# A change to a kernel

A Trainium2 kernel in raw Bass. Each change is traced through the code before it is run; then its result is given, and at the end why.

## The inputs

The reference program's inputs, by name, type and shape:

~~~text
x: float32 [16, 128, 128]
fside_Bx1x1024x16_0: float32 [16, 1, 128, 16]
cond_1024: float32 [16, 128]
L0_cond_W: float32 [128, 128]
L0_cond_fc_bias: float32 [128]
L0_ffn_W1: float32 [512, 128]
L0_ffn_b1: float32 [512]
L0_ffn_W2: float32 [128, 512]
L0_ffn_b2: float32 [128]
L1_cond_Wxz: float32 [128, 128]
L1_cond_bxz: float32 [128]
L1_cond_Whz: float32 [128, 128]
L1_cond_bhz: float32 [128]
L1_cond_Wxr: float32 [128, 128]
L1_cond_bxr: float32 [128]
L1_cond_Whr: float32 [128, 128]
L1_cond_bhr: float32 [128]
L1_cond_Wxh: float32 [128, 128]
L1_cond_bxh: float32 [128]
L1_cond_Whh: float32 [128, 128]
L1_cond_bhh: float32 [128]
L1_cond_Whq: float32 [128, 128]
L1_cond_bhq: float32 [128]
L1_ffn_router_w: float32 [32, 128]
L1_ffn_router_b: float32 [32]
L1_ffn_weights1: float32 [32, 128, 32]
L1_ffn_bias1: float32 [32, 32]
L1_ffn_weights2: float32 [32, 32, 128]
L1_ffn_bias2: float32 [32, 128]
~~~

## The kernel

This version passes the check below. Parts that the changes do not touch are left out, as marked.

~~~python
from contextlib import ExitStack
import numpy as np
import concourse.bass as bass
from concourse import mybir
F32 = mybir.dt.float32
BF16 = mybir.dt.bfloat16
F16 = mybir.dt.float16
U32 = mybir.dt.uint32
ALU = mybir.AluOpType
ACT = mybir.ActivationFunctionType
AX = mybir.AxisListType
B, T, C = 16, 128, 128
R = 16
FF = 4 * C
NF = FF // C
E, HE = 32, 32
NE = E * HE // 128
STEPS = 16
K = T // STEPS
N = STEPS * B
EPS = 1e-5
HIDDEN_AT = [6 + c for c in range(8)]
LAST_HIDDEN_AT = [4, 5, 6, 7, 9, 10, 11, 12]
PRE_GROUPS = [range(0, 4), range(4, 8), range(8, 12), range(12, 14), range(14, 16)]
LOW_RANK_SCALE = 1.0 / (C * R)
KEEP_WARM = 6
OFF = 1e30
V_FC, V_COND, V_B1, V_B2, V_BHQ = 0, 1, 1 + B, 1 + B + NF, 2 + B + NF
NV = V_BHQ + 1
WXR, WXZ, WXH, WHR, WHZ, WHH, WHQ = range(7)
GATES = 3
def cols(k, n=N):
    return slice(k * n, (k + 1) * n)
def build(nc, xT, xsT, vT, early, vectors, ffn, gru, gate_bias, consts, expand, router,
          w1, w2, bias1, bias2, outT):
    ctx = ExitStack()
    with ctx:
        def sb(name, shape, dt=F32):
            return ctx.enter_context(nc.sbuf_tensor(name, shape, dt))
        def bank(name):
            return ctx.enter_context(nc.psum_tensor(name, [128, 512], F32))
        def sem(name):
            return ctx.enter_context(nc.semaphore(name))
# ... lines 44 to 48 left out
        ffn_sb = sb("ffn_sb", [128, 2, FF])
        gru_sb = sb("gru_sb", [128, 7, C])
        gb_sb = sb("gb_sb", [3, 2, GATES, C])
        const_sb = sb("const_sb", [128, 128 + E + 3])
        expand_sb = sb("expand_sb", [E, NE * 128])
        router_sb = sb("router_sb", [128, 2, E])
        b1_sb = sb("b1_sb", [NE, 128])
        w1_sb = sb("w1_sb", [128, NE * 128])
        w2_sb = sb("w2_sb", [128, NE, C])
        b2_sb = sb("b2_sb", [E, C])
        weff = sb("weff", [128, B, C])
        seq_bias = sb("seq_bias", [128, B])
        pre = sb("pre", [128, 3, 4, T])
        g = sb("g", [128, T * B])
        g_hi = sb("g_hi", [128, T * B], F16)
        g_lo = sb("g_lo", [128, T * B], F16)
        ones = sb("ones", [128, 128])
        ones3 = sb("ones3", [3, N], BF16)
        asum = sb("asum", [128, 2])
        gam = sb("gam", [128, 2])
        thr = sb("thr", [128, 2])
# ... lines 70 to 74 left out
        gres = sb("gres", [3, 2, GATES * C])
        gpart = sb("gpart", [3, 2, GATES * C], BF16)
        gpick = sb("gpick", [3, 4, GATES * C], BF16)
        gbias3 = sb("gbias3", [3, GATES * C], BF16)
        gru_hi = sb("gru_hi", [128, WHQ, C], F16)
        gru_lo = sb("gru_lo", [128, WHQ, C], F16)
        w1_hi = sb("w1_hi", [128, NE * 128], F16)
# ... lines 82 to 84 left out
        router_hi = sb("router_hi", [128, E], F16)
        router_lo = sb("router_lo", [128, E], F16)
        ident = sb("ident", [128, 128], BF16)
        expand_off = sb("expand_off", [E + 3, NE * 128], BF16)
        b1res = sb("b1res", [NE, 2, 128])
        b1part = sb("b1part", [NE, 3, 128], BF16)
        b2res = sb("b2res", [E, 2, C])
        b2part = sb("b2part", [E, 3, C], BF16)
        x1 = sb("x1", [128, T * B])
        x1_hi = sb("x1_hi", [128, N], F16)
        x1_lo = sb("x1_lo", [128, N], F16)
# ... lines 96 to 101 left out
        lg = sb("lg", [128, 2, E])
        top = sb("top", [128, 2, 8])
        idx = sb("idx", [128, 2, 8], U32)
        pen = sb("pen", [128, 2, E], BF16)
        penT = sb("penT", [E + 3, N], BF16)
        maskT = sb("maskT", [E, N], BF16)
        res = sb("res", [128, 2, N])
        y_last_hi = sb("y_last_hi", [128, 2, 128], F16)
        y_last_lo = sb("y_last_lo", [128, 2, 128], F16)
        lg_last = sb("lg_last", [128, 2, E])
        top_last = sb("top_last", [128, 2, 8])
        idx_last = sb("idx_last", [128, 2, 8], U32)
        pen_last = sb("pen_last", [128, 2, E], BF16)
        penT_last = sb("penT_last", [E + 3, 2, 128], BF16)
        maskT_last = sb("maskT_last", [E, 2, 128], BF16)
        hid_last_hi = sb("hid_last_hi", [128, 2, NE, 128], F16)
        hid_last_lo = sb("hid_last_lo", [128, 2, NE, 128], F16)
        r_sb = sb("r_sb", [128, 2, B])
# ... lines 120 to 130 left out
        F_bank = [bank("F0"), bank("F1")]
        O_bank = bank("O")
# ... lines 133 to 135 left out
        maskT_ps = L_bank[:, 320:320 + N // 2].bitcast(BF16)
# ... lines 137 to 141 left out
            ("v_in", "early_in", "vec_in", "ffn_in", "gru_in", "xs_in"))
        gb_in, const_in, expand_in, router_in, w1_in, w2_in, b1_in, b2_in = (sem(n) for n in
            ("gb_in", "const_in", "expand_in", "router_in", "w1_in", "w2_in", "b1_in", "b2_in"))
        ones_set, pen_ones = sem("ones_set"), sem("pen_ones")
        vv_mm, weff_made, pre_mm, pre_made, g_made = (sem(n) for n in
            ("vv_mm", "weff_made", "pre_mm", "pre_made", "g_made"))
        bias_made, asum_made, gamma_mm, thr_step, below_made, wq_made = (sem(n) for n in
            ("bias_made", "asum_made", "gamma_mm", "thr_step", "below_made", "wq_made"))
        gb_step, b1_step, b1_rows, b2_step, ident_made, expand_made = (sem(n) for n in
            ("gb_step", "b1_step", "b1_rows", "b2_step", "ident_made", "expand_made"))
# ... lines 152 to 161 left out
        turn_mm, pens_turned, masks_made = sem("turn_mm"), sem("pens_turned"), sem("masks_made")
# ... lines 163 to 172 left out
        last_pen, last_turn_mm, last_masks, last_hid_mm, last_hi, last_lo, last_out_mm, last_res, last_sent = (
            sem("last_" + n) for n in ("pen", "turn_mm", "masks", "hid_mm", "hi", "lo", "out_mm", "res", "sent"))
        block = ctx.enter_context(nc.Block())
        def hist_col(par, t):
            if t < 0:
                par, t = 1 - par, STEPS - 1
            return hist[:, par, t * B:(t + 1) * B]
        @block.sync
        def _(sp):
            sp.dma_start(v_sb[:, 0:4, :], vT[:, 0:4, :]).then_inc(v_first_in, 16)
            sp.dma_start(v_sb[:, 4:B, :], vT[:, 4:B, :]).then_inc(v_in, 16)
            for i in range(4):
                sp.dma_start(x_sb[:, 4 * i:4 * i + 4, :], xT[:, 4 * i:4 * i + 4, :]).then_inc(x_in[i], 16)
            sp.dma_start(router_sb[:], router).then_inc(router_in, 16)
            sp.dma_start(w2_sb[:], w2).then_inc(w2_in, 16)
            sp.dma_start(b2_sb[:], bias2).then_inc(b2_in, 16)
            sp.dma_start(b1_sb[:], bias1).then_inc(b1_in, 16)
            sp.dma_start(xs_sb[:], xsT).then_inc(xs_in, 16)
            sp.wait_ge(b1_step, 5)
            for i in range(3):
                sp.dma_start(expand_off[E + i:E + i + 1, :].rearrange("o (c n) -> o c n", c=NE),
                             b1part[:, i, :]).then_inc(b1_rows, 16)
            for f in range(K - 1):
                sp.wait_ge(res_made, f + 1)
                sp.dma_start(outT[:, cols(f)], res[:, f % 2, :]).then_inc(out_sent, 16)
                sp.wait_ge(out_sent, 16 * f + 16)
            for h in range(2):
                sp.wait_ge(last_res, h + 1)
                sp.dma_start(outT[:, (K - 1) * N + h * 128:(K - 1) * N + (h + 1) * 128],
                             res[:, (K - 1) % 2, h * 128:(h + 1) * 128]).then_inc(last_sent, 16)
            sp.wait_ge(last_sent, 32)
        @block.gpsimd
        def _(pool):
            pool.dma_start(gb_sb[:], gate_bias).then_inc(gb_in, 16)
            pool.dma_start(const_sb[:], consts).then_inc(const_in, 16)
            nc.gpsimd.memset(ones[:], 1.0).then_inc(ones_set, 1)
            nc.gpsimd.memset(ones3[:], 1.0).then_inc(ones_set, 1)
            pool.wait_ge(gb_in, 16)
            pool.wait_ge(const_in, 16)
            flat = gb_sb[:].rearrange("p s g c -> p s (g c)")
            pick = const_sb[:, 128 + E:128 + E + 3]
            t_t, t_s = nc.gpsimd.tensor_tensor, nc.gpsimd.tensor_scalar
            t_t(gsum[:], flat[:, 0, :], flat[:, 1, :], ALU.add).then_inc(gb_step, 1)
            pool.wait_ge(gb_step, 1)
            t_s(gpart[:, 0, :], gsum[:], 0.0, None, ALU.add).then_inc(gb_step, 1)
            pool.wait_ge(gb_step, 2)
            t_t(gres[:, 0, :], gsum[:], gpart[:, 0, :], ALU.subtract).then_inc(gb_step, 1)
            pool.wait_ge(gb_step, 3)
            t_s(gpart[:, 1, :], gres[:, 0, :], 0.0, None, ALU.add).then_inc(gb_step, 1)
            pool.wait_ge(gb_step, 4)
            t_t(gres[:, 1, :], gres[:, 0, :], gpart[:, 1, :], ALU.subtract).then_inc(gb_step, 1)
            t_s(gpick[:, 0, :], gpart[:, 0, :], pick[0:3, 0:1], None, ALU.mult).then_inc(gb_step, 1)
            t_s(gpick[:, 1, :], gpart[:, 1, :], pick[0:3, 1:2], None, ALU.mult).then_inc(gb_step, 1)
            pool.wait_ge(gb_step, 7)
            t_s(gpick[:, 2, :], gres[:, 1, :], pick[0:3, 2:3], None, ALU.mult).then_inc(gb_step, 1)
            t_t(gpick[:, 3, :], gpick[:, 0, :], gpick[:, 1, :], ALU.add).then_inc(gb_step, 1)
            pool.wait_ge(gb_step, 9)
            t_t(gbias3[:], gpick[:, 2, :], gpick[:, 3, :], ALU.add).then_inc(gb_step, 1)
            pool.wait_ge(g_hi_made, 1)
            nc.gpsimd.tensor_tensor(g_lo[:, cols(1)], g[:, cols(1)], g_hi[:, cols(1)],
                                    ALU.subtract).then_inc(g_lo_made, 2)
        @block.scalar
        def _(act):
            act.dma_start(wt_sb[:], early).then_inc(early_in, 16)
            act.dma_start(vec[:], vectors).then_inc(vec_in, 16)
            act.dma_start(ffn_sb[:], ffn).then_inc(ffn_in, 16)
            act.dma_start(gru_sb[:], gru).then_inc(gru_in, 16)
            act.dma_start(expand_sb[:], expand).then_inc(expand_in, 16)
            act.dma_start(w1_sb[:], w1).then_inc(w1_in, 16)
            def ffn_relu_full(n, j):
                act.wait_ge(ffn_hid_mm, n * NF + j + 1)
                if n == 0 and j >= 2:
                    act.wait_ge(ffn0_out, j - 1)
                if n > 0 and j >= 2:
                    act.wait_ge(ffn_lo, (n - 1) * NF + j - 1)
                nc.scalar.activation(hid[:, j % 2, :], F_bank[j % 2][:, 0:N], ACT.Relu,
                                     bias=vec[:, V_B1 + j:V_B1 + j + 1]).then_inc(ffn_relu, 1)
            def ffn_relu_high(n, j):
                act.wait_ge(ffn_hid_mm, n * NF + j + 1)
                nc.scalar.activation(hid_hi[:, j, :], F_bank[j % 2][:, 0:N], ACT.Relu,
                                     bias=vec[:, V_B1 + j:V_B1 + j + 1]).then_inc(ffn_hi, 1)
            def y_high(q):
                act.wait_ge(whq_mm, q + 1)
                nc.scalar.activation(y_hi[:], L_bank[:, 0:N], ACT.Identity,
                                     bias=vec[:, V_BHQ:V_BHQ + 1]).then_inc(y_hi_made, 1)
            def turned_penalties(q):
                act.wait_ge(turn_mm, q + 1)
                nc.scalar.copy(penT[0:E, :], maskT_ps[0:E, :]).then_inc(pens_turned, 1)
            def turned_masks(q):
                nc.scalar.activation(maskT[:], maskT_ps[0:E, :], ACT.Identity, bias=1.0).then_inc(masks_made, 1)
            def expert_high(q, c):
                act.wait_ge(exp_hid_mm, q * NE + c + 1)
                if c >= 4:
                    act.wait_ge(exp_out_mm, q * NE + c - 3)
                nc.scalar.activation(hid_hi[:, c % 4, :], F_bank[c % 2][:, 0:N], ACT.Relu).then_inc(exp_hi, 1)
            def x1_high(n):
                act.wait_ge(x1_made, n + 1)
                nc.scalar.copy(x1_hi[:], x1[:, cols(n)]).then_inc(x1_hi_made, 1)
            def g_high(n):
                nc.scalar.copy(g_hi[:, cols(n)], g[:, cols(n)]).then_inc(g_hi_made, 1)
            def weight_high(t):
                if 5 <= t < 9:
                    act.wait_ge(w1_in, 16)
                    at = cols(t - 5)
                    nc.scalar.copy(w1_hi[:, at], w1_sb[:, at]).then_inc(w1_hi_made, 1)
                if 9 <= t < 13:
                    act.wait_ge(w2_in, 16)
                    at = slice(2 * (t - 9), 2 * (t - 9) + 2)
                    nc.scalar.copy(w2_hi[:, at, :], w2_sb[:, at, :]).then_inc(w2_hi_made, 1)
            def expander(i):
                act.wait_ge(expand_in, 16)
                nc.scalar.mul(expand_off[0:E, cols(i)], expand_sb[:, cols(i)], OFF).then_inc(expand_made, 1)
            def last_y_high(h):
                act.wait_ge(last_y_mm, h + 1)
                nc.scalar.activation(y_last_hi[:, h, :], L_bank[:, 0:128], ACT.Identity,
                                     bias=vec[:, V_BHQ:V_BHQ + 1]).then_inc(last_y_hi, 1)
            def last_turned(h):
                act.wait_ge(last_turn_mm, h + 1)
                nc.scalar.copy(penT_last[0:E, h, :], maskT_ps[0:E, 0:128]).then_inc(last_masks, 1)
                nc.scalar.activation(maskT_last[:, h, :], maskT_ps[0:E, 0:128], ACT.Identity,
                                     bias=1.0).then_inc(last_masks, 1)
            def last_relu(h, c):
                act.wait_ge(last_hid_mm, h * NE + c + 2)
                nc.scalar.activation(hid_last_hi[:, h, c:c + 2, :],
                                     last_hid_bank[c // 2][:, 0:256].rearrange("p (c n) -> p c n", c=2),
                                     ACT.Relu).then_inc(last_hi, 1)
            for i, seqs in enumerate(PRE_GROUPS):
                act.wait_ge(pre_made, i + 1)
                nc.scalar.activation(g[:].rearrange("p (t b) -> p b t", b=B)[:, seqs.start:seqs.stop, :],
                                     pre[:, i % 3, 0:len(seqs), :], ACT.Gelu).then_inc(g_made, 1)
            for j in range(NF):
                ffn_relu_full(0, j)
            for k in range(K):
                par, experts, feed, last = k % 2, k > 0, k < K - 1, k == K - 1
                hidden_at = LAST_HIDDEN_AT if last else HIDDEN_AT
                for t in range(STEPS):
                    p, step = t % 2, k * STEPS + t
                    act.wait_ge(r_mm, step + 1)
                    nc.scalar.activation(r_sb[:, p, :], R_bank[par][:, t * B:(t + 1) * B],
                                         ACT.Sigmoid).then_inc(r_made, 1)
# ... lines 313 to 354 left out
        def _(dve):
            def x1_evacuate(n):
                dve.wait_ge(ffn_out_mm, n)
                nc.vector.scalar_tensor_tensor(out=x1[:, cols(n)], in0=O_bank[:, 0:N], scalar=vec[:, V_B2:V_B2 + 1],
                                               in1=xs_sb[:, cols(n)], op0=ALU.add, op1=ALU.add).then_inc(x1_made, 1)
            def x1_evacuate_first():
                dve.wait_ge(ffn0_out, NF)
                nc.vector.scalar_tensor_tensor(
                    out=x1[:, cols(0)].rearrange("p (t b) -> p t b", b=B),
                    in0=O_bank[:, 0:N].rearrange("p (t b) -> p t b", b=B),
                    scalar=vec[:, V_B2:V_B2 + 1],
                    in1=x_sb[:, :, cols(0, STEPS)].rearrange("p b t -> p t b"),
                    op0=ALU.add, op1=ALU.add).then_inc(x1_made, 1)
            def x1_low(n, half):
                dve.wait_ge(x1_hi_made, n)
                at = slice(half * 128, half * 128 + 128)
                nc.vector.tensor_tensor(x1_lo[:, at], x1[:, n * N + half * 128:n * N + half * 128 + 128],
                                        x1_hi[:, at], ALU.subtract).then_inc(x1_lo_made, 1)
            def g_low(n, half):
                dve.wait_ge(g_hi_made, n)
                at = slice(n * N + half * 128, n * N + half * 128 + 128)
                nc.vector.tensor_tensor(g_lo[:, at], g[:, at], g_hi[:, at], ALU.subtract).then_inc(g_lo_made, 1)
            def ffn_low(n, j):
                dve.wait_ge(ffn_relu, n * NF + j + 1)
                nc.vector.tensor_tensor(hid_lo[:, j, :], hid[:, j % 2, :], hid_hi[:, j, :],
                                        ALU.subtract).then_inc(ffn_lo, 1)
            def y_low(q):
                dve.wait_ge(y_hi_made, q + 1)
                nc.vector.scalar_tensor_tensor(out=y_lo[:], in0=L_bank[:, 0:N], scalar=vec[:, V_BHQ:V_BHQ + 1],
                                               in1=y_hi[:], op0=ALU.add, op1=ALU.subtract).then_inc(y_lo_made, 1)
            def logits(q):
                dve.wait_ge(logit_mm, q + 1)
                nc.vector.tensor_tensor(
                    lg[:], L_bank[:, N:N + 2 * E].rearrange("p (i e) -> p i e", i=2),
                    router_sb[:, 1:2, :].broadcast_to([128, 2, E]), ALU.add).then_inc(logits_made, 1)
            def best_logit(q):
                dve.wait_ge(logits_made, q + 1)
                for i in range(2):
                    nc.vector.max(top[:, i, :], lg[:, i, :]).then_inc(top_made, 1)
            def best_expert(q):
                dve.wait_ge(top_made, 2 * q + 2)
                for i in range(2):
                    nc.vector.max_index(idx[:, i, :], top[:, i, :], lg[:, i, :]).then_inc(idx_made, 1)
            def penalties(q):
                dve.wait_ge(idx_made, 2 * q + 2)
                for i in range(2):
                    nc.vector.tensor_scalar(pen[:, i, :], const_sb[:, 128:128 + E], idx[:, i, 0:1], 1.0,
                                            ALU.is_equal, ALU.subtract).then_inc(pen_made, 1)
            def expert_low(q, c):
                dve.wait_ge(exp_hi, q * NE + c + 1)
                nc.vector.scalar_tensor_tensor(out=hid_lo[:, c % 4, :], in0=F_bank[c % 2][:, 0:N], scalar=0.0,
                                               in1=hid_hi[:, c % 4, :], op0=ALU.max,
                                               op1=ALU.subtract).then_inc(exp_lo, 1)
            def finish(q):
                dve.wait_ge(exp_out_mm, q * NE + NE)
                if q >= 2:
                    dve.wait_ge(out_sent, 16 * (q - 1))
                nc.vector.scalar_tensor_tensor(out=res[:, q % 2, :], in0=O_bank[:, 0:N], scalar=0.0,
                                               in1=x1[:, cols(q)], op0=ALU.max,
                                               op1=ALU.add).then_inc(res_made, 1)
            def last_y_low(h):
                dve.wait_ge(last_y_hi, h + 1)
                nc.vector.scalar_tensor_tensor(out=y_last_lo[:, h, :], in0=L_bank[:, 0:128],
                                               scalar=vec[:, V_BHQ:V_BHQ + 1], in1=y_last_hi[:, h, :],
                                               op0=ALU.add, op1=ALU.subtract).then_inc(last_y_lo, 1)
            def last_best_logit(h):
                dve.wait_ge(last_logit_mm, h + 1)
                nc.vector.tensor_tensor(lg_last[:, h, :], L_bank[:, N:N + E], router_sb[:, 1, :],
                                        ALU.add).then_inc(last_logits, 1)
                dve.wait_ge(last_logits, h + 1)
                nc.vector.max(top_last[:, h, :], lg_last[:, h, :]).then_inc(last_top, 1)
            def last_best_expert(h):
                dve.wait_ge(last_top, h + 1)
                nc.vector.max_index(idx_last[:, h, :], top_last[:, h, :], lg_last[:, h, :]).then_inc(last_idx, 1)
                dve.wait_ge(last_idx, h + 1)
                nc.vector.tensor_scalar(pen_last[:, h, :], const_sb[:, 128:128 + E], idx_last[:, h, 0:1], 1.0,
                                        ALU.is_equal, ALU.subtract).then_inc(last_pen, 1)
            def last_low(h, c):
                dve.wait_ge(last_hi, (h * NE + c) // 2 + 1)
                nc.vector.scalar_tensor_tensor(
                    out=hid_last_lo[:, h, c:c + 2, :],
                    in0=last_hid_bank[c // 2][:, 0:256].rearrange("p (c n) -> p c n", c=2), scalar=0.0,
                    in1=hid_last_hi[:, h, c:c + 2, :], op0=ALU.max, op1=ALU.subtract).then_inc(last_lo, 1)
            def last_finish(h):
                dve.wait_ge(last_out_mm, h + 1)
                if h == 0:
                    dve.wait_ge(out_sent, (K - 2) * 16)
                half = slice(h * 128, (h + 1) * 128)
                nc.vector.scalar_tensor_tensor(
                    out=res[:, (K - 1) % 2, half], in0=last_out_bank[h][:, 0:128], scalar=0.0,
                    in1=x1[:, (K - 1) * N + h * 128:(K - 1) * N + (h + 1) * 128],
                    op0=ALU.max, op1=ALU.add).then_inc(last_res, 1)
            nc.vector.memset(penT[E:E + 3, :], 1.0).then_inc(pen_ones, 1)
            nc.vector.memset(penT_last[E:E + 3, :, :], 1.0).then_inc(pen_ones, 1)
            dve.wait_ge(vec_in, 16)
            nc.vector.tensor_scalar(seq_bias[:], vec[:, V_COND:V_COND + B], vec[:, V_FC:V_FC + 1], None,
                                    ALU.add).then_inc(bias_made, 1)
            h0 = vec[:, V_COND:V_COND + B]
            nc.vector.tensor_copy(hist[:, 1, (STEPS - 1) * B:N], h0).then_inc(h_made, 1)
            nc.vector.tensor_copy(m_p[:, 0, 0, :], h0).then_inc(m_hi, 1)
            dve.wait_ge(m_hi, 1)
            nc.vector.tensor_tensor(m_p[:, 0, 1, :], h0, m_p[:, 0, 0, :], ALU.subtract).then_inc(m_lo, 1)
            def effective_weights(i):
                dve.wait_ge(vv_mm, i + 1)
                nc.vector.scalar_tensor_tensor(
                    out=weff[:, 4 * i:4 * i + 4, :],
                    in0=vv_bank[i][:].rearrange("p (b c) -> p b c", b=4), scalar=LOW_RANK_SCALE,
                    in1=wt_sb[:].rearrange("p (o c) -> p o c", o=1).broadcast_to([128, 4, C]),
                    op0=ALU.mult, op1=ALU.add).then_inc(weff_made, 1)
            def pre_activations(i):
                dve.wait_ge(pre_mm, i + 1)
                if i >= 3:
                    dve.wait_ge(g_made, i - 2)
                seqs, n = PRE_GROUPS[i], len(PRE_GROUPS[i])
                nc.vector.tensor_tensor(
                    pre[:, i % 3, 0:n, :], pre_bank[i][:, 0:n * T].rearrange("p (b t) -> p b t", b=n),
                    seq_bias[:, seqs.start:seqs.stop].rearrange("p (b o) -> p b o", o=1).broadcast_to([128, n, T]),
                    ALU.add).then_inc(pre_made, 1)
            def below_threshold(w):
                nc.vector.tensor_scalar(below[:, w, :], ffn_sb[:, w, :], nthr[:, w:w + 1], None,
                                        ALU.is_lt).then_inc(below_made, 1)
            def ternary(w):
                dve.wait_ge(below_made, w + 1)
                nc.vector.scalar_tensor_tensor(out=wq[:, w, :], in0=ffn_sb[:, w, :], scalar=thr[:, w:w + 1],
                                               in1=below[:, w, :], op0=ALU.is_gt,
                                               op1=ALU.subtract).then_inc(wq_made, 1)
# ... lines 481 to 507 left out
            dve.wait_ge(gru_hi_made, 1)
            nc.vector.tensor_tensor(gru_lo[:], gru_sb[:, 0:WHQ, :], gru_hi[:], ALU.subtract).then_inc(gru_lo_made, 1)
            dve.wait_ge(g_made, len(PRE_GROUPS))
            nc.vector.tensor_copy(g_hi[:, cols(1)], g[:, cols(1)]).then_inc(g_hi_made, 1)
            x1_evacuate_first()
            def first_early(t):
# ... lines 514 to 516 left out
                if t == 2:
                    dve.wait_ge(router_hi_made, 1)
                    nc.vector.tensor_tensor(router_lo[:], router_sb[:, 0, :], router_hi[:],
                                            ALU.subtract).then_inc(router_lo_made, 1)
                if t == 3:
                    nc.vector.tensor_copy(ident[:], const_sb[:, 0:128]).then_inc(ident_made, 1)
                if t == 4:
                    dve.wait_ge(b2_in, 16)
                    nc.vector.tensor_copy(b2part[:, 0, :], b2_sb[:]).then_inc(b2_step, 1)
                if t == 5:
                    dve.wait_ge(b2_step, 1)
                    nc.vector.tensor_tensor(b2res[:, 0, :], b2_sb[:], b2part[:, 0, :], ALU.subtract).then_inc(b2_step, 1)
                if t == 8:
                    dve.wait_ge(b2_step, 2)
                    nc.vector.tensor_copy(b2part[:, 1, :], b2res[:, 0, :]).then_inc(b2_step, 1)
                if t == 11:
                    dve.wait_ge(b2_step, 3)
                    nc.vector.tensor_tensor(b2res[:, 1, :], b2res[:, 0, :], b2part[:, 1, :], ALU.subtract).then_inc(b2_step, 1)
                if t == 12:
                    dve.wait_ge(b2_step, 4)
                    nc.vector.tensor_copy(b2part[:, 2, :], b2res[:, 1, :]).then_inc(b2_step, 1)
                if t == 13:
                    dve.wait_ge(b1_step, 1)
                    nc.vector.tensor_tensor(b1res[:, 0, :], b1_sb[:], b1part[:, 0, :], ALU.subtract).then_inc(b1_step, 1)
                if t == 14:
                    dve.wait_ge(b1_step, 2)
# ... lines 543 to 640 left out
        def _(pe):
            mm = nc.tensor.matmul
            def three(out, w_hi, w_lo, a_hi, a_lo, stop, start=False):
                mm(out, w_lo, a_hi, start=start, stop=False)
                mm(out, w_hi, a_hi, start=False, stop=False)
                return mm(out, w_hi, a_lo, start=False, stop=stop)
            def ffn_hidden(n, j):
                if j == 0:
                    pe.wait_ge(g_lo_made, 2 * n)
                if j >= 2:
                    pe.wait_ge(ffn_relu, n * NF + j - 1)
                w = wq16[:, 0, j * 128:(j + 1) * 128]
                mm(F_bank[j % 2][:, 0:N], w, g_hi[:, cols(n)], start=True, stop=False)
                mm(F_bank[j % 2][:, 0:N], w, g_lo[:, cols(n)], start=False, stop=True).then_inc(ffn_hid_mm, 1)
            def ffn_out(n, j):
                w = wq16[:, 1, j * 128:(j + 1) * 128]
                if j == 0 and n >= 3:
                    pe.wait_ge(res_made, n - 2)
                pe.wait_ge(ffn_lo, (n - 1) * NF + j + 1)
                mm(O_bank[:, 0:N], w, hid_hi[:, j, :], start=(j == 0), stop=False)
                i = mm(O_bank[:, 0:N], w, hid_lo[:, j, :], start=False, stop=(j == NF - 1))
                if j == NF - 1:
                    i.then_inc(ffn_out_mm, 1)
            def projection(par, gate):
                return [R_bank[par][:, 0:N], ZH_bank[par][:, 0:N], ZH_bank[par][:, N:2 * N]][gate]
            def project_bias(par, gate):
                mm(projection(par, gate), gbias3[:, gate * C:(gate + 1) * C], ones3[:], start=(gate < 2), stop=False,
                   skip_group_check=True)
            def project_first(gate):
                mm(projection(0, gate), gru_sb[:, WXR + gate, :], x1[:, cols(0)], start=False, stop=False,
                   skip_group_check=True)
            def project(n, gate, part):
                w, a = [(gru_lo, x1_hi), (gru_hi, x1_hi), (gru_hi, x1_lo)][part]
                mm(projection(n % 2, gate), w[:, WXR + gate, :], a[:], start=False, stop=False,
                   skip_group_check=True)
            def whq(q, half):
                at = slice(half * (N // 2), (half + 1) * (N // 2))
                i = mm(L_bank[:, at], gru_sb[:, WHQ, :], hist[:, q % 2, at], start=True, stop=True)
                if half == 1:
                    i.then_inc(whq_mm, 1)
            def router_logits(q):
                pe.wait_ge(y_lo_made, q + 1)
                for i in range(2):
                    out, tok = L_bank[:, N + i * E:N + (i + 1) * E], slice(i * 128, (i + 1) * 128)
                    mm(out, y_lo[:, tok], router_hi[:], start=True, stop=False)
                    mm(out, y_hi[:, tok], router_hi[:], start=False, stop=False)
                    ins = mm(out, y_hi[:, tok], router_lo[:], start=False, stop=True)
                ins.then_inc(logit_mm, 1)
            def turn_masks(q):
                pe.wait_ge(pen_made, 2 * q + 2)
                for i in range(2):
                    ins = nc.tensor.transpose(maskT_ps[0:E, i * 128:(i + 1) * 128], pen[:, i, :], ident[:])
                ins.then_inc(turn_mm, 1)
            def expert_hidden(q, c):
                if c >= 2:
                    pe.wait_ge(exp_lo, q * NE + c - 1)
                block_c = slice(c * 128, (c + 1) * 128)
                three(F_bank[c % 2][:, 0:N], w1_hi[:, block_c], w1_lo[:, block_c], y_hi[:], y_lo[:], False, start=True)
            def expert_offset(q, c):
                if c == 0:
                    pe.wait_ge(pens_turned, q + 1)
                block_c = slice(c * 128, (c + 1) * 128)
                mm(F_bank[c % 2][:, 0:N], expand_off[:, block_c], penT[:], start=False,
                   stop=True).then_inc(exp_hid_mm, 1)
            def expert_bias2(q):
                pe.wait_ge(masks_made, q + 1)
                if q < K - 2:
                    pe.wait_ge(x1_made, q + 3)
                for i in range(3):
                    mm(O_bank[:, 0:N], b2part[:, i, :], maskT[:], start=(i == 0), stop=False)
            def expert_out(q, c):
                pe.wait_ge(exp_lo, q * NE + c + 1)
                three(O_bank[:, 0:N], w2_hi[:, c, :], w2_lo[:, c, :], hid_hi[:, c % 4, :], hid_lo[:, c % 4, :],
                      c == NE - 1).then_inc(exp_out_mm, 1)
            def last_whq(h):
                mm(L_bank[:, 0:128], gru_sb[:, WHQ, :], hist[:, (K - 1) % 2, h * 128:(h + 1) * 128],
                   start=True, stop=True).then_inc(last_y_mm, 1)
            def last_router_logits(h):
                pe.wait_ge(last_y_lo, h + 1)
                out = L_bank[:, N:N + E]
                mm(out, y_last_lo[:, h, :], router_hi[:], start=True, stop=False)
                mm(out, y_last_hi[:, h, :], router_hi[:], start=False, stop=False)
                mm(out, y_last_hi[:, h, :], router_lo[:], start=False, stop=True).then_inc(last_logit_mm, 1)
            def last_turn_masks(h):
                pe.wait_ge(last_pen, h + 1)
                nc.tensor.transpose(maskT_ps[0:E, 0:128], pen_last[:, h, :], ident[:]).then_inc(last_turn_mm, 1)
            def last_hidden(h, c):
                if h == 1 and c % 2 == 0:
                    pe.wait_ge(last_lo, c // 2 + 1)
                out = last_hid_bank[c // 2][:, (c % 2) * 128:(c % 2 + 1) * 128]
                block_c = slice(c * 128, (c + 1) * 128)
                three(out, w1_hi[:, block_c], w1_lo[:, block_c], y_last_hi[:, h, :], y_last_lo[:, h, :],
                      False, start=True)
                if c == 0:
                    pe.wait_ge(last_masks, 2 * h + 2)
                mm(out, expand_off[:, block_c], penT_last[:, h, :], start=False, stop=True).then_inc(last_hid_mm, 1)
            def last_out(h, c):
                out = last_out_bank[h][:, 0:128]
                if c == 0:
                    for i in range(3):
                        mm(out, b2part[:, i, :], maskT_last[:, h, :], start=(i == 0), stop=False)
                if c % 2 == 0:
                    pe.wait_ge(last_lo, (h * NE + c) // 2 + 1)
                ins = three(out, w2_hi[:, c, :], w2_lo[:, c, :], hid_last_hi[:, h, c, :],
                            hid_last_lo[:, h, c, :], c == NE - 1)
                if c == NE - 1:
                    ins.then_inc(last_out_mm, 1)
            def product(out, gate, part, low=False):
                if not low:
                    mm(out, gru_lo[:, WHR + gate, :], part, start=False, stop=False, skip_group_check=True)
                return mm(out, gru_hi[:, WHR + gate, :], part, start=False, stop=low, skip_group_check=True)
            def low_rank(i):
                for b in range(4 * i, 4 * i + 4):
                    ins = mm(vv_bank[i][:, (b % 4) * C:(b % 4 + 1) * C], v_sb[:, b, :], v_sb[:, b, :],
                             start=True, stop=True)
                ins.then_inc(vv_mm, 1)
            def pre_product(i):
                seqs = PRE_GROUPS[i]
                pe.wait_ge(weff_made, seqs.start // 4 + 1)
                pe.wait_ge(x_in[seqs.start // 4], 16)
                for j, b in enumerate(seqs):
                    ins = mm(pre_bank[i][:, j * T:(j + 1) * T], weff[:, b, :], x_sb[:, b, :],
                             start=True, stop=True)
                ins.then_inc(pre_mm, 1)
# ... lines 765 to 779 left out
            def first_hidden(j):
                if j >= 2:
                    pe.wait_ge(ffn_relu, j - 1)
                mm(F_bank[j % 2][:, 0:N], wq[:, 0, j * 128:(j + 1) * 128], g[:, cols(0)],
                   start=True, stop=True).then_inc(ffn_hid_mm, 1)
            def first_out(j):
                pe.wait_ge(ffn_relu, j + 1)
                mm(O_bank[:, 0:N], wq[:, 1, j * 128:(j + 1) * 128], hid[:, j % 2, :],
                   start=(j == 0), stop=(j == NF - 1)).then_inc(ffn0_out, 1)
# ... lines 789 to 904 left out
def kernel(x, fside_Bx1x1024x16_0, cond_1024, L0_cond_W, L0_cond_fc_bias, L0_ffn_W1, L0_ffn_b1,
# ... lines 906 to 915 left out
    arrays = {
# ... lines 917 to 923 left out
                                          L1_cond_Whz, L1_cond_Whh, L1_cond_Whq)], 1),
        "gate_bias": np.stack([np.stack([np.stack([a(L1_cond_bxr), a(L1_cond_bxz), a(L1_cond_bxh)]),
                                         np.stack([a(L1_cond_bhr), a(L1_cond_bhz), a(L1_cond_bhh)])])] * 3),
        "consts": np.concatenate([np.eye(128, dtype=f32), np.tile(np.arange(E, dtype=f32), (128, 1)),
                                  np.eye(128, 3, dtype=f32)], 1),
        "expand": np.repeat(np.eye(E, dtype=f32), HE, axis=1),
        "router": np.stack([a(L1_ffn_router_w).T, np.stack([a(L1_ffn_router_b)] * 128)], 1),
# ... lines 931 to 937 left out
    args = [nc.dram_tensor(n, v.shape, mybir.dt.from_np(v.dtype), kind="ExternalInput").ap()
            for n, v in arrays.items()]
    out = nc.dram_tensor("outT", (C, T * B), F32, kind="ExternalOutput").ap()
# ... lines 941 to 944 left out
~~~

## The check

Each version is built for the chip and then run in the instruction-level simulator with its race detector on. The run must end, and the outputs must be finite and agree with the reference within bounds. A version can fail by a data race, a semaphore race, a deadlock, NaN or inf, wrong values, a read of memory that it has not written, or a refusal by the build. The simulator fills memory that was never written with NaN and refuses most reads of bytes that still belong to an earlier tile.

## Change 1, to the kernel above

~~~diff
--- before.py
+++ after.py
@@ -24,7 +24,9 @@
 PRE_GROUPS = [range(0, 4), range(4, 8), range(8, 12), range(12, 14), range(14, 16)]
 LOW_RANK_SCALE = 1.0 / (C * R)
 KEEP_WARM = 6
+PEN_ROWS, BIAS_ROWS, MASK_ROWS = slice(0, E), slice(E, E + 3), slice(2 * E, 3 * E)
 OFF = 1e30
+NZ = 7
 V_FC, V_COND, V_B1, V_B2, V_BHQ = 0, 1, 1 + B, 1 + B + NF, 2 + B + NF
 NV = V_BHQ + 1
 WXR, WXZ, WXH, WHR, WHZ, WHH, WHQ = range(7)
@@ -49,13 +51,13 @@
         ffn_sb = sb("ffn_sb", [128, 2, FF])
         gru_sb = sb("gru_sb", [128, 7, C])
         gb_sb = sb("gb_sb", [3, 2, GATES, C])
-        const_sb = sb("const_sb", [128, 128 + E + 3])
+        const_sb = sb("const_sb", [128, 128 + 2 * E + 3])
         expand_sb = sb("expand_sb", [E, NE * 128])
         router_sb = sb("router_sb", [128, 2, E])
         b1_sb = sb("b1_sb", [NE, 128])
         w1_sb = sb("w1_sb", [128, NE * 128])
         w2_sb = sb("w2_sb", [128, NE, C])
-        b2_sb = sb("b2_sb", [E, C])
+        b2_sb = sb("b2_sb", [128, C])
         weff = sb("weff", [128, B, C])
         seq_bias = sb("seq_bias", [128, B])
         pre = sb("pre", [128, 3, 4, T])
@@ -63,7 +65,7 @@
         g_hi = sb("g_hi", [128, T * B], F16)
         g_lo = sb("g_lo", [128, T * B], F16)
         ones = sb("ones", [128, 128])
-        ones3 = sb("ones3", [3, N], BF16)
+        ones16 = sb("ones16", [128, N], BF16)
         asum = sb("asum", [128, 2])
         gam = sb("gam", [128, 2])
         thr = sb("thr", [128, 2])
@@ -75,7 +77,7 @@
         gres = sb("gres", [3, 2, GATES * C])
         gpart = sb("gpart", [3, 2, GATES * C], BF16)
         gpick = sb("gpick", [3, 4, GATES * C], BF16)
-        gbias3 = sb("gbias3", [3, GATES * C], BF16)
+        gbias = sb("gbias", [128, GATES * C], BF16)
         gru_hi = sb("gru_hi", [128, WHQ, C], F16)
         gru_lo = sb("gru_lo", [128, WHQ, C], F16)
         w1_hi = sb("w1_hi", [128, NE * 128], F16)
@@ -85,11 +87,11 @@
         router_hi = sb("router_hi", [128, E], F16)
         router_lo = sb("router_lo", [128, E], F16)
         ident = sb("ident", [128, 128], BF16)
-        expand_off = sb("expand_off", [E + 3, NE * 128], BF16)
+        expand_off = sb("expand_off", [128, NE * 128], BF16)
         b1res = sb("b1res", [NE, 2, 128])
         b1part = sb("b1part", [NE, 3, 128], BF16)
-        b2res = sb("b2res", [E, 2, C])
-        b2part = sb("b2part", [E, 3, C], BF16)
+        b2res = sb("b2res", [128, 2, C])
+        b2part = sb("b2part", [128, 3, C], BF16)
         x1 = sb("x1", [128, T * B])
         x1_hi = sb("x1_hi", [128, N], F16)
         x1_lo = sb("x1_lo", [128, N], F16)
@@ -102,18 +104,16 @@
         lg = sb("lg", [128, 2, E])
         top = sb("top", [128, 2, 8])
         idx = sb("idx", [128, 2, 8], U32)
-        pen = sb("pen", [128, 2, E], BF16)
-        penT = sb("penT", [E + 3, N], BF16)
-        maskT = sb("maskT", [E, N], BF16)
+        pen = sb("pen", [128, 2, 128], BF16)
+        mask = sb("mask", [128, N], BF16)
         res = sb("res", [128, 2, N])
         y_last_hi = sb("y_last_hi", [128, 2, 128], F16)
         y_last_lo = sb("y_last_lo", [128, 2, 128], F16)
         lg_last = sb("lg_last", [128, 2, E])
         top_last = sb("top_last", [128, 2, 8])
         idx_last = sb("idx_last", [128, 2, 8], U32)
-        pen_last = sb("pen_last", [128, 2, E], BF16)
-        penT_last = sb("penT_last", [E + 3, 2, 128], BF16)
-        maskT_last = sb("maskT_last", [E, 2, 128], BF16)
+        pen_last = sb("pen_last", [128, 2, 128], BF16)
+        mask_last = sb("mask_last", [128, 2, 128], BF16)
         hid_last_hi = sb("hid_last_hi", [128, 2, NE, 128], F16)
         hid_last_lo = sb("hid_last_lo", [128, 2, NE, 128], F16)
         r_sb = sb("r_sb", [128, 2, B])
@@ -142,7 +142,7 @@
             ("v_in", "early_in", "vec_in", "ffn_in", "gru_in", "xs_in"))
         gb_in, const_in, expand_in, router_in, w1_in, w2_in, b1_in, b2_in = (sem(n) for n in
             ("gb_in", "const_in", "expand_in", "router_in", "w1_in", "w2_in", "b1_in", "b2_in"))
-        ones_set, pen_ones = sem("ones_set"), sem("pen_ones")
+        ones_set, zeros_set, pen_ones = sem("ones_set"), sem("zeros_set"), sem("pen_ones")
         vv_mm, weff_made, pre_mm, pre_made, g_made = (sem(n) for n in
             ("vv_mm", "weff_made", "pre_mm", "pre_made", "g_made"))
         bias_made, asum_made, gamma_mm, thr_step, below_made, wq_made = (sem(n) for n in
@@ -185,7 +185,7 @@
                 sp.dma_start(x_sb[:, 4 * i:4 * i + 4, :], xT[:, 4 * i:4 * i + 4, :]).then_inc(x_in[i], 16)
             sp.dma_start(router_sb[:], router).then_inc(router_in, 16)
             sp.dma_start(w2_sb[:], w2).then_inc(w2_in, 16)
-            sp.dma_start(b2_sb[:], bias2).then_inc(b2_in, 16)
+            sp.dma_start(b2_sb[MASK_ROWS, :], bias2).then_inc(b2_in, 16)
             sp.dma_start(b1_sb[:], bias1).then_inc(b1_in, 16)
             sp.dma_start(xs_sb[:], xsT).then_inc(xs_in, 16)
             sp.wait_ge(b1_step, 5)
@@ -206,11 +206,11 @@
             pool.dma_start(gb_sb[:], gate_bias).then_inc(gb_in, 16)
             pool.dma_start(const_sb[:], consts).then_inc(const_in, 16)
             nc.gpsimd.memset(ones[:], 1.0).then_inc(ones_set, 1)
-            nc.gpsimd.memset(ones3[:], 1.0).then_inc(ones_set, 1)
+            nc.gpsimd.memset(ones16[:], 1.0).then_inc(ones_set, 1)
             pool.wait_ge(gb_in, 16)
             pool.wait_ge(const_in, 16)
             flat = gb_sb[:].rearrange("p s g c -> p s (g c)")
-            pick = const_sb[:, 128 + E:128 + E + 3]
+            pick = const_sb[:, 128 + 2 * E:128 + 2 * E + 3]
             t_t, t_s = nc.gpsimd.tensor_tensor, nc.gpsimd.tensor_scalar
             t_t(gsum[:], flat[:, 0, :], flat[:, 1, :], ALU.add).then_inc(gb_step, 1)
             pool.wait_ge(gb_step, 1)
@@ -227,7 +227,8 @@
             t_s(gpick[:, 2, :], gres[:, 1, :], pick[0:3, 2:3], None, ALU.mult).then_inc(gb_step, 1)
             t_t(gpick[:, 3, :], gpick[:, 0, :], gpick[:, 1, :], ALU.add).then_inc(gb_step, 1)
             pool.wait_ge(gb_step, 9)
-            t_t(gbias3[:], gpick[:, 2, :], gpick[:, 3, :], ALU.add).then_inc(gb_step, 1)
+            pool.wait_ge(zeros_set, 1)
+            t_t(gbias[0:3, :], gpick[:, 2, :], gpick[:, 3, :], ALU.add).then_inc(gb_step, 1)
             pool.wait_ge(g_hi_made, 1)
             nc.gpsimd.tensor_tensor(g_lo[:, cols(1)], g[:, cols(1)], g_hi[:, cols(1)],
                                     ALU.subtract).then_inc(g_lo_made, 2)
@@ -257,9 +258,10 @@
                                      bias=vec[:, V_BHQ:V_BHQ + 1]).then_inc(y_hi_made, 1)
             def turned_penalties(q):
                 act.wait_ge(turn_mm, q + 1)
-                nc.scalar.copy(penT[0:E, :], maskT_ps[0:E, :]).then_inc(pens_turned, 1)
+                nc.scalar.copy(mask[PEN_ROWS, :], maskT_ps[PEN_ROWS, :]).then_inc(pens_turned, 1)
             def turned_masks(q):
-                nc.scalar.activation(maskT[:], maskT_ps[0:E, :], ACT.Identity, bias=1.0).then_inc(masks_made, 1)
+                nc.scalar.activation(mask[MASK_ROWS, :], maskT_ps[MASK_ROWS, :], ACT.Identity,
+                                     bias=1.0).then_inc(masks_made, 1)
             def expert_high(q, c):
                 act.wait_ge(exp_hid_mm, q * NE + c + 1)
                 if c >= 4:
@@ -281,6 +283,7 @@
                     nc.scalar.copy(w2_hi[:, at, :], w2_sb[:, at, :]).then_inc(w2_hi_made, 1)
             def expander(i):
                 act.wait_ge(expand_in, 16)
+                act.wait_ge(zeros_set, NZ)
                 nc.scalar.mul(expand_off[0:E, cols(i)], expand_sb[:, cols(i)], OFF).then_inc(expand_made, 1)
             def last_y_high(h):
                 act.wait_ge(last_y_mm, h + 1)
@@ -288,8 +291,8 @@
                                      bias=vec[:, V_BHQ:V_BHQ + 1]).then_inc(last_y_hi, 1)
             def last_turned(h):
                 act.wait_ge(last_turn_mm, h + 1)
-                nc.scalar.copy(penT_last[0:E, h, :], maskT_ps[0:E, 0:128]).then_inc(last_masks, 1)
-                nc.scalar.activation(maskT_last[:, h, :], maskT_ps[0:E, 0:128], ACT.Identity,
+                nc.scalar.copy(mask_last[PEN_ROWS, h, :], maskT_ps[PEN_ROWS, 0:128]).then_inc(last_masks, 1)
+                nc.scalar.activation(mask_last[MASK_ROWS, h, :], maskT_ps[MASK_ROWS, 0:128], ACT.Identity,
                                      bias=1.0).then_inc(last_masks, 1)
             def last_relu(h, c):
                 act.wait_ge(last_hid_mm, h * NE + c + 2)
@@ -395,10 +398,13 @@
                 dve.wait_ge(top_made, 2 * q + 2)
                 for i in range(2):
                     nc.vector.max_index(idx[:, i, :], top[:, i, :], lg[:, i, :]).then_inc(idx_made, 1)
+            experts_twice = const_sb[:, 128:128 + 2 * E].rearrange("p (a e) -> p a e", a=2)
+            def blocks(row):
+                return row.rearrange("p (a b e) -> p a b e", a=2, b=2)[:, :, 0, :]
             def penalties(q):
                 dve.wait_ge(idx_made, 2 * q + 2)
                 for i in range(2):
-                    nc.vector.tensor_scalar(pen[:, i, :], const_sb[:, 128:128 + E], idx[:, i, 0:1], 1.0,
+                    nc.vector.tensor_scalar(blocks(pen[:, i, :]), experts_twice, idx[:, i, 0:1], 1.0,
                                             ALU.is_equal, ALU.subtract).then_inc(pen_made, 1)
             def expert_low(q, c):
                 dve.wait_ge(exp_hi, q * NE + c + 1)
@@ -427,7 +433,7 @@
                 dve.wait_ge(last_top, h + 1)
                 nc.vector.max_index(idx_last[:, h, :], top_last[:, h, :], lg_last[:, h, :]).then_inc(last_idx, 1)
                 dve.wait_ge(last_idx, h + 1)
-                nc.vector.tensor_scalar(pen_last[:, h, :], const_sb[:, 128:128 + E], idx_last[:, h, 0:1], 1.0,
+                nc.vector.tensor_scalar(blocks(pen_last[:, h, :]), experts_twice, idx_last[:, h, 0:1], 1.0,
                                         ALU.is_equal, ALU.subtract).then_inc(last_pen, 1)
             def last_low(h, c):
                 dve.wait_ge(last_hi, (h * NE + c) // 2 + 1)
@@ -444,8 +450,11 @@
                     out=res[:, (K - 1) % 2, half], in0=last_out_bank[h][:, 0:128], scalar=0.0,
                     in1=x1[:, (K - 1) * N + h * 128:(K - 1) * N + (h + 1) * 128],
                     op0=ALU.max, op1=ALU.add).then_inc(last_res, 1)
-            nc.vector.memset(penT[E:E + 3, :], 1.0).then_inc(pen_ones, 1)
-            nc.vector.memset(penT_last[E:E + 3, :, :], 1.0).then_inc(pen_ones, 1)
+            for tile in (gbias, pen, mask, pen_last, mask_last, b2part, expand_off):
+                nc.vector.memset(tile[:], 0.0).then_inc(zeros_set, 1)
+            dve.wait_ge(zeros_set, NZ)
+            nc.vector.memset(mask[BIAS_ROWS, :], 1.0).then_inc(pen_ones, 1)
+            nc.vector.memset(mask_last[BIAS_ROWS, :, :], 1.0).then_inc(pen_ones, 1)
             dve.wait_ge(vec_in, 16)
             nc.vector.tensor_scalar(seq_bias[:], vec[:, V_COND:V_COND + B], vec[:, V_FC:V_FC + 1], None,
                                     ALU.add).then_inc(bias_made, 1)
@@ -522,19 +531,20 @@
                     nc.vector.tensor_copy(ident[:], const_sb[:, 0:128]).then_inc(ident_made, 1)
                 if t == 4:
                     dve.wait_ge(b2_in, 16)
-                    nc.vector.tensor_copy(b2part[:, 0, :], b2_sb[:]).then_inc(b2_step, 1)
+                    nc.vector.tensor_copy(b2part[MASK_ROWS, 0, :], b2_sb[MASK_ROWS, :]).then_inc(b2_step, 1)
                 if t == 5:
                     dve.wait_ge(b2_step, 1)
-                    nc.vector.tensor_tensor(b2res[:, 0, :], b2_sb[:], b2part[:, 0, :], ALU.subtract).then_inc(b2_step, 1)
+                    nc.vector.tensor_tensor(b2res[MASK_ROWS, 0, :], b2_sb[MASK_ROWS, :],
+                                            b2part[MASK_ROWS, 0, :], ALU.subtract).then_inc(b2_step, 1)
                 if t == 8:
                     dve.wait_ge(b2_step, 2)
-                    nc.vector.tensor_copy(b2part[:, 1, :], b2res[:, 0, :]).then_inc(b2_step, 1)
+                    nc.vector.tensor_copy(b2part[MASK_ROWS, 1, :], b2res[MASK_ROWS, 0, :]).then_inc(b2_step, 1)
                 if t == 11:
                     dve.wait_ge(b2_step, 3)
-                    nc.vector.tensor_tensor(b2res[:, 1, :], b2res[:, 0, :], b2part[:, 1, :], ALU.subtract).then_inc(b2_step, 1)
+                    nc.vector.tensor_tensor(b2res[MASK_ROWS, 1, :], b2res[MASK_ROWS, 0, :], b2part[MASK_ROWS, 1, :], ALU.subtract).then_inc(b2_step, 1)
                 if t == 12:
                     dve.wait_ge(b2_step, 4)
-                    nc.vector.tensor_copy(b2part[:, 2, :], b2res[:, 1, :]).then_inc(b2_step, 1)
+                    nc.vector.tensor_copy(b2part[MASK_ROWS, 2, :], b2res[MASK_ROWS, 1, :]).then_inc(b2_step, 1)
                 if t == 13:
                     dve.wait_ge(b1_step, 1)
                     nc.vector.tensor_tensor(b1res[:, 0, :], b1_sb[:], b1part[:, 0, :], ALU.subtract).then_inc(b1_step, 1)
@@ -664,7 +674,7 @@
             def projection(par, gate):
                 return [R_bank[par][:, 0:N], ZH_bank[par][:, 0:N], ZH_bank[par][:, N:2 * N]][gate]
             def project_bias(par, gate):
-                mm(projection(par, gate), gbias3[:, gate * C:(gate + 1) * C], ones3[:], start=(gate < 2), stop=False,
+                mm(projection(par, gate), gbias[:, gate * C:(gate + 1) * C], ones16[:], start=(gate < 2), stop=False,
                    skip_group_check=True)
             def project_first(gate):
                 mm(projection(0, gate), gru_sb[:, WXR + gate, :], x1[:, cols(0)], start=False, stop=False,
@@ -689,7 +699,7 @@
             def turn_masks(q):
                 pe.wait_ge(pen_made, 2 * q + 2)
                 for i in range(2):
-                    ins = nc.tensor.transpose(maskT_ps[0:E, i * 128:(i + 1) * 128], pen[:, i, :], ident[:])
+                    ins = nc.tensor.transpose(maskT_ps[:, i * 128:(i + 1) * 128], pen[:, i, :], ident[:])
                 ins.then_inc(turn_mm, 1)
             def expert_hidden(q, c):
                 if c >= 2:
@@ -698,16 +708,16 @@
                 three(F_bank[c % 2][:, 0:N], w1_hi[:, block_c], w1_lo[:, block_c], y_hi[:], y_lo[:], False, start=True)
             def expert_offset(q, c):
                 if c == 0:
-                    pe.wait_ge(pens_turned, q + 1)
+                    pe.wait_ge(masks_made, q + 1)
                 block_c = slice(c * 128, (c + 1) * 128)
-                mm(F_bank[c % 2][:, 0:N], expand_off[:, block_c], penT[:], start=False,
+                mm(F_bank[c % 2][:, 0:N], expand_off[:, block_c], mask[:], start=False,
                    stop=True).then_inc(exp_hid_mm, 1)
             def expert_bias2(q):
                 pe.wait_ge(masks_made, q + 1)
                 if q < K - 2:
                     pe.wait_ge(x1_made, q + 3)
                 for i in range(3):
-                    mm(O_bank[:, 0:N], b2part[:, i, :], maskT[:], start=(i == 0), stop=False)
+                    mm(O_bank[:, 0:N], b2part[:, i, :], mask[:], start=(i == 0), stop=False)
             def expert_out(q, c):
                 pe.wait_ge(exp_lo, q * NE + c + 1)
                 three(O_bank[:, 0:N], w2_hi[:, c, :], w2_lo[:, c, :], hid_hi[:, c % 4, :], hid_lo[:, c % 4, :],
@@ -723,7 +733,7 @@
                 mm(out, y_last_hi[:, h, :], router_lo[:], start=False, stop=True).then_inc(last_logit_mm, 1)
             def last_turn_masks(h):
                 pe.wait_ge(last_pen, h + 1)
-                nc.tensor.transpose(maskT_ps[0:E, 0:128], pen_last[:, h, :], ident[:]).then_inc(last_turn_mm, 1)
+                nc.tensor.transpose(maskT_ps[:, 0:128], pen_last[:, h, :], ident[:]).then_inc(last_turn_mm, 1)
             def last_hidden(h, c):
                 if h == 1 and c % 2 == 0:
                     pe.wait_ge(last_lo, c // 2 + 1)
@@ -733,12 +743,12 @@
                       False, start=True)
                 if c == 0:
                     pe.wait_ge(last_masks, 2 * h + 2)
-                mm(out, expand_off[:, block_c], penT_last[:, h, :], start=False, stop=True).then_inc(last_hid_mm, 1)
+                mm(out, expand_off[:, block_c], mask_last[:, h, :], start=False, stop=True).then_inc(last_hid_mm, 1)
             def last_out(h, c):
                 out = last_out_bank[h][:, 0:128]
                 if c == 0:
                     for i in range(3):
-                        mm(out, b2part[:, i, :], maskT_last[:, h, :], start=(i == 0), stop=False)
+                        mm(out, b2part[:, i, :], mask_last[:, h, :], start=(i == 0), stop=False)
                 if c % 2 == 0:
                     pe.wait_ge(last_lo, (h * NE + c) // 2 + 1)
                 ins = three(out, w2_hi[:, c, :], w2_lo[:, c, :], hid_last_hi[:, h, c, :],
@@ -924,7 +934,7 @@
                                           L1_cond_Whz, L1_cond_Whh, L1_cond_Whq)], 1),
         "gate_bias": np.stack([np.stack([np.stack([a(L1_cond_bxr), a(L1_cond_bxz), a(L1_cond_bxh)]),
                                          np.stack([a(L1_cond_bhr), a(L1_cond_bhz), a(L1_cond_bhh)])])] * 3),
-        "consts": np.concatenate([np.eye(128, dtype=f32), np.tile(np.arange(E, dtype=f32), (128, 1)),
+        "consts": np.concatenate([np.eye(128, dtype=f32), np.tile(np.arange(E, dtype=f32), (128, 2)),
                                   np.eye(128, 3, dtype=f32)], 1),
         "expand": np.repeat(np.eye(E, dtype=f32), HE, axis=1),
         "router": np.stack([a(L1_ffn_router_w).T, np.stack([a(L1_ffn_router_b)] * 128)], 1),
~~~

### Trace

1. Diff, in order.
- Constants: `PEN_ROWS` 0:32, `BIAS_ROWS` 32:35, `MASK_ROWS` 64:96, and `NZ = 7`.
- `const_sb` goes to 195 columns. `b2_sb`, `b2res`, `b2part`, `expand_off` and `gbias` span 128 partitions, and `ones16` replaces `ones3`.
- `pen` and `pen_last` become 128 wide. `penT`/`maskT` merge into `mask`, and the `_last` pair merges into `mask_last`.
- New semaphore `zeros_set`.
- The `bias2` DMA lands on rows 64:96.
- Pool: `ones16` memset, `pick` offset, a wait on `zeros_set` 1, and the write to `gbias[0:3]`.
- ACT: turned copies by row block; `expander` waits for `NZ`.
- DVE: penalties written through `blocks`, seven zero memsets, a wait, two memsets of ones, and b2 steps on rows 64:96.
- PE: full-height transposes, 128-row bias matmuls, and `expert_offset` waiting on `masks_made`.
- Host: `np.tile` with (128, 2).

2. Host and shape arithmetic. `consts` is 128 + 64 + 3 = 195 columns, equal to `128 + 2 * E + 3`. `pick` starts at 192, where `np.eye(128, 3)` begins. `experts_twice` covers 128:192, viewed as [128, 2, 32], with 0..31 in each half. `blocks(row)` splits 128 columns into a, b, e = 2, 2, 32 and takes b = 0, so columns 0:32 and 64:96, shape [128, 2, 32]. Input and output match, and after the transpose these columns become partitions 0:32 and 64:96, exactly `PEN_ROWS` and `MASK_ROWS`.

3. Space. Merging the masks saves 512 bytes per partition twice. `pen` and `pen_last` grow 384 each and `const_sb` grows 128. The net is −128 bytes, since narrower tiles already reserved their bytes on every partition. Space does not decide anything.

4. Are the rows that now take part in the contraction all written? The loop memsets `gbias, pen, mask, pen_last, mask_last, b2part, expand_off`: seven tiles, seven increments, equal to `NZ`. `ones16` is wholly set to 1.0. `b2_sb` and `b2res` are unwritten outside 64:96, but each read is `[MASK_ROWS, ...]`. So no NaN row enters a matmul.

5. Do the zero fills race with the later fills?
- On DVE, `dve.wait_ge(zeros_set, NZ)` follows the loop, so the memsets of ones, the penalties and `b2part` copies come after all seven.
- Pool writes `gbias[0:3]` after `zeros_set` 1. `gbias` is first in the tuple and the Trainium skill's PSUM page gives VectorE a strict FIFO queue, so the first increment belongs to it. All increments come from one engine.
- ACT writes `expand_off[0:E]` after `zeros_set` 7.
- The SP rows 32:35 wait for `b1_step` 5. The second step is issued by DVE at t == 13, after the DVE wait for 7, so the DMA is behind the memset.
- ACT writes `mask` after `turn_mm`, which follows `pen_made`, which follows the DVE wait.

6. Values of the expert offset. `expand_off` has 1e30 one-hot columns in rows 0:32, bias parts in 32:35, and zero elsewhere. `mask` has 0 or −1 in 0:32, 1.0 in 32:35, and 1 or 0 in 64:96. The product is −1e30 for unchosen experts plus the bias. The mask rows meet zeros. For `b2part`, only rows 64:96 are nonzero, and they meet pen + 1. Penalty rows meet zeros, and 0 × −1 is finite. For gates, `gbias` rows 3:128 are zero against ones. The sums are the old ones.

7. Could the wider transposes break a group in `L_bank`? `maskT_ps` occupies fp32 columns 320:448, 256 BF16 columns. The skill's PSUM page says a 2-byte transpose clears the bank's bits as `first_mm` does, and now all four quadrants are involved. In the block loop, the other groups there are `whq` with `start=True, stop=True` and the three-matmul logits. The logits group is issued without a break, and `logit_mm` precedes the penalties that gate the transpose. No open group spans it. Each 128-element run is even and starts on a 4-byte boundary, so each element lands where addressed.

8. Bank conflicts in `L_bank`? ACT now reads quadrants 0 and 2 where it read quadrant 0 twice. The second read is followed by `masks_made`, and `expert_offset(q, 0)` waits for `masks_made` q + 1, later than the old wait. PE is therefore held back further than before from its next writes. The two ACT reads stay on one engine.

9. RAW on `mask`: PE reads all rows after `masks_made`. The copy of `PEN_ROWS` is the earlier ACT instruction, and ACT is strict FIFO, so the increment of the later one covers it. For the last block, `last_masks` 2h + 2 gives 2 at h = 0 and 4 at h = 1, both instructions each.

10. WAR on `mask`: `turned_penalties(q + 1)` waits for `turn_mm` q + 2. `expert_offset(q, c)` and `expert_bias2(q)` are PE instructions for the prior block, and the skill states that matmuls complete in program order. The old `maskT` write hung on the same wait. Their issue order is in omitted lines, so this closes only as far as printed. `mask_last` has a slot per h.

11. Does the moved wait make a cycle? `expert_high(q, 0)` on ACT waits for `exp_hid_mm` q·8 + 1, which now needs `masks_made` q + 1. For q = 0: transpose, `turn_mm` 1, `pens_turned` 1, `masks_made` 1, offset, `exp_hid_mm` 1. This runs provided `turned_masks` precedes the high part and any later `r_mm` wait behind PE's offset. The ACT calls are in omitted lines. `turned_masks` has no wait of its own and relies on an earlier ACT wait for `turn_mm`, which fits a call after `turned_penalties`, but that is not proof. The last block uses `last_turned`, which does both at once.

12. Operand legality. Start partitions are 0, 32 and 64. DVE subtractions on `b2_sb` and `b2part` both start at 64, in one quadrant. Transposes are [128, 128] BF16 in and out. Pool touches only SBUF. The immediate `bias=1.0` now goes with partitions 64:96, and no printed rule forbids it. `pens_turned` is left without a printed waiter, which harms nothing.

13. Weighing. No certain fault appears in printed lines. The riskiest new accesses are PE's full-height reads of `mask` and `expand_off`, closed by the seven memsets with `dve.wait_ge(zeros_set, NZ)` and by `pe.wait_ge(masks_made, q + 1)`. The remaining doubt is the ACT placement of `turned_masks`, where a hang would be the failure. The forecast is a pass.

Verdict before the run: it passes the check (chance of passing: 79 in 100).

### Result

The version passed the check. It also gave the right result on a Trainium2 chip.

## Why change 1 passed

A near version failed with a data race:

~~~text
RaceCondition: Single-core race (core 0)
READ(mask) without proper synchronization with prior op WRITE(mask) which is Activation instruction #627, but this READ is only synchronized with Activation instructions through #626.
Prior Instruction I-1285 : ACT TensorCopy wait:S[turn_mm]>=7 out=[dt.bfloat16@mask_set:[[256, 32], [1, 256]]] in=[dt.bfloat16@L_set+640:[[1024, 32], [1, 256]]]  update:S[pens_turned]++1
Current Instruction I-7405 :  PE Matmult out=[dt.float32@O_set:[[512, 128], [1, 256]]] in=[dt.bfloat16@mask_set:[[256, 128], [1, 256]], dt.bfloat16@b2part_set:[[384, 128], [1, 128]]] start_tensor_calc=True stop_tensor_calc=False tile_size=(128, 128) tile_position=(0, 0) 
~~~

From that version to this one:

~~~diff
--- before.py
+++ after.py
@@ -714,4 +714,5 @@
                    stop=True).then_inc(exp_hid_mm, 1)
             def expert_bias2(q):
+                pe.wait_ge(masks_made, q + 1)
                 if q < K - 2:
                     pe.wait_ge(x1_made, q + 3)
~~~

The riskiest access is the full-height read of `mask` in `expert_bias2`. Two ACT instructions fill it: `turned_penalties` copies `PEN_ROWS`, then `turned_masks` writes `MASK_ROWS` and increments `masks_made`. The old `maskT[:]` operand held only the second one's output. Now `b2part`, zero outside rows 64:96, still makes PE read the penalty rows.

The line that keeps this right is `pe.wait_ge(masks_made, q + 1)` in `expert_bias2`. The near version lacks exactly that line. Its message names the ACT copy with `turn_mm` >= 7, so q = 6, as the write, and the PE matmul of `mask` with `b2part` that starts the group (i = 0) as the read. PE was ordered only through Activation #626, and the copy is #627. With K = 8, q = 6 equals K - 2, so the `x1_made` wait is skipped too. The same wait in `expert_offset` was present and did not help, so that matmul was not behind it (the issue order is in omitted lines). That earlier blocks were covered through the `masks_made` wait in `expert_offset` is likely.

The deciding rule comes from the message: a read must be synchronized with every prior write of its bytes. The code supplies the increment; the Trainium skill's PSUM page makes ScalarE's queue strict FIFO, so the later instruction's increment also covers the copy.

The trace in hindsight. The forecast was right. Step 9 decided it: PE reads all rows after `masks_made`, and the later ACT instruction's increment covers the earlier copy. Step 13 quoted the wait but did not say that `expert_bias2` needs its own; the near run shows that it does. Steps 10 and 11 rested on left-out lines for the PE issue order and the ACT placement of `turned_masks`; the pass settles the hang feared in step 11 and the simulator's view of the rewrite of `mask`. Step 12 rested partly on no printed rule against `bias=1.0` on rows 64:96; the build and the chip run accepted it.

To carry over. When two tiles filled by separate instructions are merged and a matmul reads the full height, check at each matmul that a wait ahead of it on PE covers the last writer of every row, including rows multiplied by zeros, and do not count on a wait in another function whose issue order is unseen.
